# A change to a kernel

A Trainium2 kernel in raw Bass. Each change is traced through the code before it is run; then its result is given, and at the end why.

## The inputs

From the reference program:

~~~python
kernel_name = 'mk_prb_d1_jaxref_r8_8d8976'
~~~

The reference program's inputs, by name, type and shape:

~~~text
L0_attn_x: float32 [16, 256, 128]
L0_attn_Wq: float32 [1024, 128]
L0_attn_Wk: float32 [1024, 128]
L0_attn_Wv: float32 [1024, 128]
L0_attn_Wa: float32 [1024, 128]
L0_attn_ba: float32 [1024]
L0_attn_Wb: float32 [16, 128]
L0_attn_bb: float32 [16]
L0_attn_Wg: float32 [16, 128]
L0_attn_bg: float32 [16]
L0_attn_WaR: float32 [1024, 128]
L0_attn_baR: float32 [1024]
L0_attn_Wo: float32 [128, 1024]
L0_attn_ln_w: float32 [128]
L0_attn_ln_b: float32 [128]
L0_ffn_w1_w: float32 [512, 128]
L0_ffn_w1_s: float32 [512]
L0_ffn_w2_w: float32 [512, 128]
L0_ffn_w2_s: float32 [512]
L0_ffn_h1_w: float32 [512, 512]
L0_ffn_h1_s: float32 [512]
L0_ffn_h2_w: float32 [512, 512]
L0_ffn_h2_s: float32 [512]
L0_ffn_w3_w: float32 [128, 512]
L0_ffn_w3_s: float32 [128]
~~~

## The kernel

This version passes the check below. Parts that the changes do not touch are left out, as marked.

~~~python
import math
from contextlib import ExitStack
import numpy as np
import concourse.bass as bass
from concourse import mybir
F32 = mybir.dt.float32
I32 = mybir.dt.int32
ALU = mybir.AluOpType
ACT = mybir.ActivationFunctionType
AX = mybir.AxisListType
P = 128
B, T, DM = 16, 256, 128
H, DH = 16, 64
DI = H * DH
HID = 512
NBLK = B * T // P
QD = H // 4
NQ = B * QD
LAST = NQ - 1
C = 64
NCH = T // C
SUB = 32
MID = SUB // 2 - 1
BASE = 16
NM = 2 * NCH * 2
RING = 4
EPS = 1e-5
NORM_MIN2 = 1e-24
NORM_SHIFT = 20
EXP_MAX = 180.0
FFN_TOK = 512
GROUPS = B * T // FFN_TOK
LANE_STEPS = 2 * (BASE - 1) + 1
OPS = 6
LANE_W = BASE * SUB
LANE_RUN = LANE_W - BASE
WCOLS = 5 * 256
KF_S, QF_S, KP_S, KF_R, QF_R = range(5)
M_ID, M_BD, M_TRI, M_Z0, M_Z1 = 0, 128, 256, 448, 480
NCONST = 512
SEMAPHORES = {
    "ld_const": "constants loaded", "ld_x0": "x of the first group loaded", "ld_x": "x of the other groups loaded",
    "ld_up": "weights and scales of FFN's first layer loaded", "ld_h1": "those of the second", "ld_h2": "those of the third", "ld_w3": "those of the last",
    "ld_small": "norm's affine, beta's, gamma's and the decays' biases, beta's and gamma's weights loaded",
    "dve_link": "VectorE's last step of the norms", "consts_set": "VectorE's small constants", "root_set": "ScalarE's first root",
    "stat_ready": "variances (first group, other groups, second norm)", "rstd_sq": "deviations", "xn_ready": "normed rows",
    "xnT_ps": "four norm tiles turned in PSUM", "xnT_sb": "they are in SBUF",
    "bg_ps": "beta's and gamma's products of 32 chunks", "bg_add": "their biases added", "bg_ready": "beta and gamma in place", "nba": "negated decay biases",
    "up_ps": "up and gate products of 128 hidden units", "silu_sb": "silu of the gate", "h1_sb": "hidden layer 1",
    "g1_ps": "products of layer 2", "g1_sb": "their gelu", "g2_ps": "products of layer 3", "g2_sb": "their gelu",
# ... lines 51 to 90 left out
def delta_rule_layer(nc, x, win, woT, wbg_in, bbg_in, nb_in, lnw, lnb,
                     w1T, w2T, h1T, h2T, w3T, s1, s2, sh1, sh2, s3, consts, out):
    ctx = ExitStack()
    with ctx:
        def sb(name, cols, dt=F32, rows=P):
            return ctx.enter_context(nc.sbuf_tensor(name, [rows, cols], dt))
        bank = [ctx.enter_context(nc.psum_tensor(f"bank{i}", [P, 512], F32)) for i in range(8)]
        s = {name: ctx.enter_context(nc.semaphore(name)) for name in SEMAPHORES}
# ... lines 99 to 108 left out
        def v3(ap, a):
            return ap.rearrange("p (a c) -> p a c", a=a)
        def v4(ap, a, b):
            return ap.rearrange("p (a b c) -> p a b c", a=a, b=b)
        block = ctx.enter_context(nc.Block())
        with ExitStack() as px:
            def sx(name, cols):
                return px.enter_context(nc.sbuf_tensor(name, [P, cols], F32))
# ... lines 117 to 119 left out
        def ring(name, n, cols):
            return [sb(f"{name}{i}", cols) for i in range(n)]
        AS = ring("AS", 3, NCH * 2 * 3 * C)
        AR = ring("AR", 3, NCH * 2 * 2 * C)
        rst = sb("rst", 2 * T)
        XF = sb("XF", NM * C)
        lane_x = sb("lane_x", LANE_W)
        lane_id = sb("lane_id", BASE * BASE)
        wt = sb("wt", WCOLS)
        wo = sb("wo", 2 * DM)
        ea = sb("ea", 4 * T)
        with ExitStack() as pa:
            def sa(name, cols):
                return pa.enter_context(nc.sbuf_tensor(name, [P, cols], F32))
            bsum = sa("bsum", 16 * NQ)
            xnT = sa("xnT", B * T)
            st = sa("st", 4 * NBLK)
            w1 = sa("w1", HID)
            w2 = sa("w2", HID)
            hw1 = sa("hw1", 4 * HID)
            hw2 = sa("hw2", 4 * HID)
            w3 = sa("w3", 4 * DM)
            sc = sa("sc", 16)
            s3b = sa("s3b", DM)
            silu = sa("silu", 4 * FFN_TOK)
            hA = sa("hA", 4 * FFN_TOK)
            hB = sa("hB", 4 * FFN_TOK)
            dn = sa("dn", FFN_TOK)
        with ExitStack() as pb:
            def sbb(name, cols, rows=P):
                return pb.enter_context(nc.sbuf_tensor(name, [rows, cols], F32))
            def ringb(name, n, cols):
                return [sbb(f"{name}{i}", cols) for i in range(n)]
            q = sbb("q", 2 * T)
            n2 = sbb("n2", 2 * T)
            kn = sbb("kn", 2 * T)
            ksq = kn
            ea1 = sbb("ea1", 2 * (T - C))
            dk = sbb("dk", 4 * T + 2 * T + NM)
            cum = sbb("cum", 4 * T)
            erel = sbb("erel", 4 * T)
            ek = sbb("ek", 4 * T + 2 * T + NM)
            efull = sbb("efull", 4 * (T - C))
            Kt = sbb("Kt", NM * 96)
            kend = sbb("kend", 4 * (T - C))
            kq = sbb("kq", 5 * 2 * T)
            KQF = ringb("KQF", RING, 5 * 2 * (T - C))
            dec = ringb("dec", RING, NM)
            vt = ringb("vt", RING, 2 * T)
            kendT = ringb("kendT", 3, 4 * (T - C))
            lane_n = sbb("lane_n", LANE_W)
            lane_t = sbb("lane_t", 64)
            Zf = ringb("Zf", 2, NM * C)
            P0 = dk
            Xc = sbb("Xc", NM * SUB)
            P1 = Xc
            Sst = ringb("Sst", 2, P)
            Rst = ringb("Rst", 2, P)
            wS = ringb("wS", 2, P)
            yS = ringb("yS", 2, P)
            wR = ringb("wR", 2, P)
            yR = ringb("yR", 2, P)
            rS = ringb("rS", 2, P)
            oS = sbb("oS", 2 * T)
        n_dram = nc.dram_tensor("n_dram", (2, 4, NM, SUB, SUB), F32).ap()
        x_dram = nc.dram_tensor("x_dram", (2, 4, NM, SUB, SUB), F32).ap()
        PA0, PA1, PR0, PR1, IV, SB, RB, OB = bank
        hd = [slice(h * DH, (h + 1) * DH) for h in range(2)]
        def kqf(n, kind, p, c):
            o = (kind * 2 + p) * (T - C) + (c - 1) * C
            return KQF[n % RING][:, o:o + C]
        def prod(n, y, c, p, kind):
            o = ((c * 2 + p) * (3 - y) + kind) * C
            return (AS, AR)[y][n % 3][:, o:o + C]
        def zf(n, y, c, p):
            m = y * 2 * NCH + c * 2 + p
            return Zf[n % 2][:, m * C:(m + 1) * C]
        def pc(t, p):
            return t[:, p * DH:(p + 1) * DH]
        def on(n):
            return 0 <= n <= LAST
        def need(eng, name, value):
            if value > 0:
                eng.wait_ge(s[name], value)
        @block.sync
        def _(sp):
            def tiles(t, lo, hi):
                return t[:, lo * DM:hi * DM].rearrange("p (n m) -> p n m", n=hi - lo), x[lo * P:hi * P, :].rearrange("(n p) m -> p n m", p=P)
            sp.dma_start(*tiles(xa, 0, 4)).then_inc(s["ld_x0"], 16)
            sp.dma_start(w1[:, :], w1T).then_inc(s["ld_up"], 16)
            sp.dma_start(sc[:, 0:4], s1).then_inc(s["ld_up"], 16)
            sp.dma_start(sc[:, 4:8], s2).then_inc(s["ld_up"], 16)
            sp.dma_start(v3(hw1[:, :], 4), h1T.rearrange("(k p) n -> p k n", p=P)).then_inc(s["ld_h1"], 16)
            sp.dma_start(sc[:, 8:12], sh1).then_inc(s["ld_h1"], 16)
            sp.dma_start(v3(hw2[:, :], 4), h2T.rearrange("(k p) n -> p k n", p=P)).then_inc(s["ld_h2"], 16)
            sp.dma_start(sc[:, 12:16], sh2).then_inc(s["ld_h2"], 16)
            sp.dma_start(v3(w3[:, :], 4), w3T.rearrange("(k p) n -> p k n", p=P)).then_inc(s["ld_w3"], 16)
            sp.dma_start(s3b[:, :], s3.partition_broadcast(P)).then_inc(s["ld_w3"], 16)
            sp.dma_start(lnp[:, 0:1], lnw).then_inc(s["ld_small"], 16)
            sp.dma_start(lnp[:, 1:2], lnb).then_inc(s["ld_small"], 16)
# ... lines 220 to 225 left out
            def load_weights(n):
                need(sp, "v_ps", n)
                sp.dma_start(wt[:, :], win[(n // B) * P:(n // B + 1) * P, :]).then_inc(s["w_loaded"], 16)
            def load_wo(n):
                need(sp, "out_ps", n)
                sp.dma_start(v3(wo[:, :], 2), woT[(n // B) * 2 * P:(n // B + 1) * 2 * P, :].rearrange("(p r) m -> r p m", p=2)).then_inc(s["wo_loaded"], 16)
# ... lines 232 to 264 left out
            def store(n):
                b = n % B
                need(sp, "acc_add", n + 1)
                sp.dma_start(out[b * T:(b + 1) * T, :].rearrange("(n p) m -> p n m", p=P), v3(acc[:, b * T:(b + 1) * T], 2)).then_inc(s["stored"], 16)
            def body(k):
                b = on(k + 2)
                if b:
                    blocks_out(k + 2, 0)
                    blocks_out(k + 2, 1)
                    lanes_in(k + 2)
                    lanes_out(k + 2)
                if on(k + 5) and (k + 5) % B == 0:
                    load_weights(k + 5)
                if on(k + 1) and (k + 1) % B == 0:
                    load_wo(k + 1)
                if on(k - 1) and k - 1 >= (QD - 1) * B:
                    store(k - 1)
# ... lines 282 to 286 left out
        def _(pe):
# ... lines 288 to 296 left out
            def turn_xn(gr):
                pe.wait_ge(s["xn_ready"], 1 if gr == 0 else 2)
                turn(gr, xc, gr)
            def turn_xh(gr):
                pe.wait_ge(s["xn_ready"], 3)
                turn(8 + gr, sq, gr)
            def beta_gamma(half):
                pe.wait_ge(s["xnT_sb"], 16)
                pe.wait_ge(s["ld_small"], 16 * 6)
                if half:
                    pe.wait_ge(s["bg_add"], 1)
                for n in range(half * 32, half * 32 + 32):
                    for h in range(2):
                        ins = pe.matmul(bank[7][hd[h], (n % 32) * 16:(n % 32 + 1) * 16], xhT[:, n * C:(n + 1) * C], wbg[:, h * H:(h + 1) * H], start=True, stop=True)
                ins.then_inc(s["bg_ps"], 1)
            def first_layer(g):
                if g == 0:
                    pe.wait_ge(s["ld_up"], 16 * 4)
                pe.wait_ge(s["xnT_sb"], g + 1)
                for o in range(4):
                    n = 4 * g + o
                    if n >= 2:
                        pe.wait_ge(s["h1_sb"], n - 1)
                    tok = xnT[:, g * FFN_TOK:(g + 1) * FFN_TOK]
                    pe.matmul(bank[2 * (o % 2)][:, :], w1[:, o * P:(o + 1) * P], tok, start=True, stop=True)
                    pe.matmul(bank[2 * (o % 2) + 1][:, :], w2[:, o * P:(o + 1) * P], tok, start=True, stop=True).then_inc(s["up_ps"], 1)
            def second_layer(g):
                if g == 0:
                    pe.wait_ge(s["ld_h1"], 16 * 2)
                for o in range(4):
                    if o < 2 and g:
                        pe.wait_ge(s["g2_sb"], 4 * g - 2 + o + 1)
                    if o >= 2:
                        pe.wait_ge(s["g1_sb"], 4 * g + o - 1)
                    for k in range(4):
                        if o == 0:
                            pe.wait_ge(s["h1_sb"], 4 * g + k + 1)
                        ins = pe.matmul(bank[4 + o % 2][:, :], hw1[:, k * HID + o * P:k * HID + (o + 1) * P], hA[:, k * FFN_TOK:(k + 1) * FFN_TOK], start=(k == 0), stop=(k == 3))
                    ins.then_inc(s["g1_ps"], 1)
            def third_layer(g):
                if g == 0:
                    pe.wait_ge(s["ld_h2"], 16 * 2)
                for o in range(4):
                    pe.wait_ge(s["g1_sb"], 4 * g + 3 + (o > 0))
                    if o >= 2:
                        pe.wait_ge(s["g2_sb"], 4 * g + o - 1)
                    for k in range(4):
                        if o == 0 and k == 3:
                            pe.wait_ge(s["g1_sb"], 4 * g + 4)
                        ins = pe.matmul(bank[4 + o % 2][:, :], hw2[:, k * HID + o * P:k * HID + (o + 1) * P], hB[:, k * FFN_TOK:(k + 1) * FFN_TOK], start=(k == 0), stop=(k == 3))
                    ins.then_inc(s["g2_ps"], 1)
            def last_layer(g):
                if g == 0:
                    pe.wait_ge(s["ld_w3"], 16 * 2)
                else:
                    pe.wait_ge(s["down_used"], g)
                for tb in range(4):
                    for k in range(4):
                        if tb == 0:
                            pe.wait_ge(s["g2_sb"], 4 * g + k + 1)
                        ins = pe.matmul(bank[6][:, tb * P:(tb + 1) * P], hA[:, k * FFN_TOK + tb * P:k * FFN_TOK + (tb + 1) * P], w3[:, k * DM:(k + 1) * DM], start=(k == 0), stop=(k == 3))
                ins.then_inc(s["down_ps"], 1)
            turn_xn(0)
            for g in range(GROUPS):
                first_layer(g)
                if 1 <= g <= 2:
                    turn_xn(3 * g - 1)
                elif 3 <= g <= 5:
                    turn_xh(3 * g - 9)
                elif g == 6:
                    beta_gamma(1)
                second_layer(g)
                if 1 <= g <= 2:
                    turn_xn(3 * g)
                elif 3 <= g <= 5:
                    turn_xh(3 * g - 8)
                third_layer(g)
                if g <= 2:
                    turn_xn(3 * g + 1)
                elif 3 <= g <= 4:
                    turn_xh(3 * g - 7)
                elif g == 5:
                    beta_gamma(0)
                last_layer(g)
            pe.wait_ge(s["ffn_added"], GROUPS)
            pe.wait_ge(s["bg_add"], 2)
            def xh(n):
                return xhT[:, (n % B) * T:(n % B + 1) * T]
            def wcol(kind, p):
                return wt[:, kind * 256 + p * P:kind * 256 + (p + 1) * P]
            def project_kq(n):
                need(pe, "w_loaded", (n // B + 1) * 16)
                need(pe, "kT_sb", 2 * (n - 1))
                need(pe, "kn", n)
                need(pe, "vt_sb", n)
                for p in range(2):
                    ins = pe.matmul(PA0[:, p * T:(p + 1) * T], wcol(1, p), xh(n), start=True, stop=True)
                ins.then_inc(s["k_ps"], 1)
                for p in range(2):
                    ins = pe.matmul(PA1[:, p * T:(p + 1) * T], wcol(0, p), xh(n), start=True, stop=True)
                ins.then_inc(s["q_ps"], 1)
            def project_a(n):
                need(pe, "q_sb", n + 1)
                for p in range(2):
                    ins = pe.matmul(PA1[:, p * T:(p + 1) * T], wcol(2, p), xh(n), start=True, stop=True)
                ins.then_inc(s["a_ps"], 1)
            def norms(n):
                need(pe, "k_sq", n + 1)
                need(pe, "er_sb", n + 1)
                pe.matmul(PA1[:, :], cst[:, M_BD:M_BD + P], ksq[:, :], start=True, stop=True).then_inc(s["n2_ps"], 1)
            def project_r(n):
                need(pe, "ea_sb", n + 1)
                for p in range(2):
                    ins = pe.matmul(PA1[:, p * T:(p + 1) * T], wcol(3, p), xh(n), start=True, stop=True)
                ins.then_inc(s["r_ps"], 1)
            def project_v(n):
                need(pe, "n2_cl", n + 1)
                for c in range(NCH):
                    for h in range(2):
                        ins = pe.matmul(PA1[hd[h], c * P:(c + 1) * P], xh(n)[:, c * C:(c + 1) * C], wt[:, 4 * 256 + h * P:4 * 256 + (h + 1) * P],
                                        start=True, stop=True)
                ins.then_inc(s["v_ps"], 1)
            def turn_kend(n):
                need(pe, "kend", n + 1)
                need(pe, "kn", min(n + 2, NQ))
                need(pe, "vt_sb", min(n + 2, NQ))
                for y in range(2):
                    for m in range(6):
                        for h in range(2):
                            ins = pe.matmul((PA0, PA1)[y][hd[h], m * DH:(m + 1) * DH], kend[hd[h], (y * 6 + m) * C:(y * 6 + m + 1) * C],
                                            ident[hd[h], hd[h]], start=True, stop=True)
                    ins.then_inc(s["kT_ps"], 1)
            def products(n, g):
                y, chunks = (0, (g,)) if g < NCH else (1, (2 * (g - NCH), 2 * (g - NCH) + 1))
                kinds, kq_first = (3, 0) if y == 0 else (2, 3)
                dst = (PR0, PR1)[g % 2]
                need(pe, "kp", n + 1)
                need(pe, "qq", n + 1)
                need(pe, "kdiag", n + 1)
                need(pe, "kfar", n + 1)
                need(pe, "pr_sb", OPS * n + g - 1)
                for ci, c in enumerate(chunks):
                    for p in range(2):
                        m = (y * 2 + p) * NCH + c
                        o = (ci * 2 + p) * kinds * C
                        for i in range(2):
                            for h in range(2):
                                rhs = v3(kq[hd[h], :], 5)[:, kq_first:kq_first + kinds, p * T + c * C + i * SUB:p * T + c * C + (i + 1) * SUB]
                                ins = pe.matmul(v3(dst[hd[h], o:o + kinds * C], kinds)[:, :, i * SUB:(i + 1) * SUB],
                                                Kt[hd[h], m * 96 + i * SUB:m * 96 + i * SUB + C], rhs, start=True, stop=True)
                ins.then_inc(s["pr_ps"], 1)
# ... lines 448 to 460 left out
            def level0_zd(n):
                need(pe, "p0_sb", n + 1)
                need(pe, "zt", n + 1)
                for m in range(NM):
                    for h in range(2):
                        ins = pe.matmul(IV[hd[h], m * SUB:(m + 1) * SUB], P0[hd[h], m * C:(m + 1) * C],
                                        v4(Zf[n % 2][hd[h], :], NM, 2)[:, m, :, BASE:], start=True, stop=True)
                ins.then_inc(s["zd0"], 1)
# ... lines 469 to 508 left out
            def s_s(n, c):
                need(pe, "sy_sb", 4 * n + c + 1)
                need(pe, "kT_sb", 2 * n + 2)
                for p in range(2):
                    for h in range(2):
                        o = (p * 3 + c) * C
                        ins = pe.matmul(SB[hd[h], 2 * P + p * DH:2 * P + (p + 1) * DH], kendT[n % 3][hd[h], o:o + C], pc(yS[c % 2], p)[hd[h], :],
                                        start=True, stop=True)
                ins.then_inc(s["ss_ps"], 1)
# ... lines 518 to 669 left out
                if d:
                    s_o(k, 0)
                    s_y(k, 1)
                if e:
                    project_out(k - 1)
                if d:
                    s_s(k, 1)
                if b:
                    products(k + 2, 5)
            for k in range(-3, LAST + 3):
                body(k)
        @block.vector
        def _(dve):
            chain = [0]
            def link(ins):
                chain[0] += 1
                ins.then_inc(s["dve_link"], 1)
                dve.wait_ge(s["dve_link"], chain[0])
            def norm(i, src, cen, tmp, dst, lo, hi):
                def n3(t):
                    return t[:, lo * DM:hi * DM].rearrange("p (n m) -> p n m", n=hi - lo)
                def bc(col):
                    return col.unsqueeze(2).to_broadcast([P, hi - lo, DM])
# ... lines 693 to 697 left out
                link(dve.tensor_reduce(var, n3(tmp), axis=AX.X, op=ALU.add))
                dve.tensor_scalar(var, var, 1.0 / DM, None, ALU.mult).then_inc(s["stat_ready"], 1)
                dve.wait_ge(s["rstd_sq"], i + 1)
                link(dve.reciprocal(rstd, std))
                dve.tensor_tensor(n3(dst), n3(cen), bc(rstd), ALU.mult).then_inc(s["xn_ready"], 1)
            def hidden(g):
                for o in range(4):
                    n = 4 * g + o
                    dve.wait_ge(s["silu_sb"], n + 1)
                    if g:
                        dve.wait_ge(s["down_ps"], g)
                    dve.scalar_tensor_tensor(out=hA[:, o * FFN_TOK:(o + 1) * FFN_TOK], in0=bank[2 * (o % 2) + 1][:, :], scalar=sc[:, 4 + o:5 + o],
                                             in1=silu[:, o * FFN_TOK:(o + 1) * FFN_TOK], op0=ALU.mult, op1=ALU.mult).then_inc(s["h1_sb"], 1)
            def add_bias(half):
                dve.wait_ge(s["ld_small"], 16 * 6)
                dve.wait_ge(s["bg_ps"], half + 1)
                dve.tensor_tensor(v3(bsum[:, half * 512:(half + 1) * 512], 32), v3(bank[7][:, :], 32),
                                  bbg[:, :].unsqueeze(1).to_broadcast([P, 32, 4 * QD]), ALU.add).then_inc(s["bg_add"], 1)
            def add_ffn(g):
                dve.wait_ge(s["ld_w3"], 16 * 2)
                dve.wait_ge(s["down_ps"], g + 1)
                dve.tensor_tensor(v3(dn[:, :], 4), v3(bank[6][:, :], 4), s3b[:, :].unsqueeze(1).to_broadcast([P, 4, DM]), ALU.mult).then_inc(s["down_used"], 1)
                dve.wait_ge(s["down_used"], g + 1)
                dve.wait_ge(s["acc_init"], 1)
                av = acc[:, g * FFN_TOK:(g + 1) * FFN_TOK]
                dve.tensor_tensor(av, av, dn[:, :], ALU.add).then_inc(s["ffn_added"], 1)
            dve.memset(small[:, 0:1], 1.0)
            dve.memset(small[:, 1:2], 0.5 * NORM_SHIFT * math.log(2.0))
# ... lines 726 to 729 left out
            for g in range(GROUPS):
# ... lines 731 to 735 left out
                    dve.tensor_tensor(acc[:, :], xa[:, :], xc[:, :], ALU.add).then_inc(s["acc_init"], 1)
                elif g == 1:
                    dve.wait_ge(s["acc_init"], 1)
                    norm(2, xc, sq, xa, sq, 0, NBLK)
                    dve.wait_ge(s["ld_small"], 16 * 6)
                    dve.tensor_scalar(nba[:, :], nba[:, :], -1.0, None, ALU.mult).then_inc(s["nba"], 1)
                elif g == 6:
                    add_bias(0)
                    add_bias(1)
                add_ffn(g)
            dve.wait_ge(s["ffn_added"], GROUPS)
            dve.wait_ge(s["bg_ready"], 1)
            dve.wait_ge(s["ready"], 1)
            cum_m = cum[:, :].rearrange("p (m i t) -> p m i t", m=NM, i=2)
            def clamp_s(n):
                need(dve, "ea_sb", n + 1)
                dve.tensor_scalar(ea[:, 0:2 * T], ea[:, 0:2 * T], EXP_MAX, None, ALU.min).then_inc(s["cl_s"], 1)
            def clamp_r(n):
                need(dve, "er_sb", n + 1)
                dve.tensor_scalar(ea[:, 2 * T:], ea[:, 2 * T:], EXP_MAX, None, ALU.min).then_inc(s["cl_r"], 1)
            def clamp_norms(n):
                need(dve, "n2_ps", n + 1)
                need(dve, "kn", n)
                dve.tensor_scalar(n2[:, :], PA1[:, :], NORM_MIN2, None, ALU.max).then_inc(s["n2_cl"], 1)
            def norm_k(n):
                need(dve, "rn_sb", n + 1)
                need(dve, "kfull", n)
                need(dve, "kfar", n)
                dve.tensor_tensor(kn[:, :], PA0[:, :], n2[:, :], ALU.mult).then_inc(s["kn"], 1)
            def running_sums(n, y):
                need(dve, ("ls_sb", "lr_sb")[y], n + 1)
                if y == 0:
                    need(dve, "e_full", n)
                    need(dve, "dfar", n)
                o = slice(y * 2 * T, (y + 1) * 2 * T)
                dve.tensor_tensor_scan(cum[:, o], rst[:, :], dk[:, o], 0.0, ALU.mult, ALU.add).then_inc(s["cum"], 1)
            def from_anchors(n):
                need(dve, "cum", 2 * n + 2)
                cv = cum[:, :].rearrange("p (g t) -> p g t", t=SUB)
                dve.tensor_tensor(dk[:, 0:4 * T].rearrange("p (g t) -> p g t", t=SUB), cv,
                                  cv[:, :, MID:MID + 1].to_broadcast([P, 2 * NM, SUB]), ALU.subtract).then_inc(s["dm"], 1)
            def both(t):
                return t[:, :].unsqueeze(1).to_broadcast([P, 2, 2 * T])
            def scale_blocks(n, y):
                need(dve, "pr_sb", OPS * n + (NCH, OPS)[y])
                nv = (AS, AR)[y][n % 3][:, :].rearrange("p (c r k t) -> p c r k t", c=NCH, r=2, t=C)[:, :, :, 0, :]
                bv = betas[:, n * NM + y * 8:n * NM + y * 8 + 8].rearrange("p (r c) -> p c r", r=2).unsqueeze(3).to_broadcast([P, NCH, 2, C])
                dve.tensor_tensor(nv, nv, bv, ALU.mult).then_inc(s["n_sb"], 1)
# ... lines 784 to 791 left out
            def operands_k(n):
                need(dve, "e_rel", n + 1)
                need(dve, "kn", n + 1)
                need(dve, "pr_ps", OPS * n)
                dve.tensor_tensor(v3(kq[:, :], 5)[:, 0:4:3, :], v3(erel[:, :], 2), both(kn), ALU.mult).then_inc(s["kk"], 1)
            def operands_q(n):
                need(dve, "e_rel", n + 1)
                need(dve, "q_sb", n + 1)
                need(dve, "pr_ps", OPS * n)
                dve.tensor_tensor(v3(kq[:, :], 5)[:, 1:5:3, :], v3(erel[:, :], 2), both(q), ALU.mult).then_inc(s["qq"], 1)
            def operands_prev(n):
                need(dve, "kk", n + 1)
                kv = v3(kq[:, :], 5)
                dve.scalar_tensor_tensor(out=kv[:, 2], in0=ea[:, 0:2 * T], scalar=1.0, in1=kv[:, 0], op0=ALU.add, op1=ALU.mult).then_inc(s["kp"], 1)
# ... lines 806 to 814 left out
            def turn_inverse(n):
                need(dve, "x_in", (n + 1) * 4 * 16)
                need(dve, "ry_ps", 4 * (n - 1))
                dve.transpose(Zf[n % 2][:, :], XF[:, :]).then_inc(s["zt"], 1)
            def level0(n):
                need(dve, "zd0", n + 1)
                need(dve, "zt", n + 1)
                mask = v3(cst[:, M_Z0:M_Z0 + SUB].bitcast(I32), 2).unsqueeze(1).to_broadcast([P, NM, 2, BASE])
                src = v4(IV[:, :], NM, 2)
                zv = Zf[n % 2][:, :].rearrange("p (m i e t) -> p m i e t", m=NM, i=2, e=2)[:, :, :, 1, :]
                dve.copy_predicated(zv, mask, src).then_inc(s["z0"], 1)
            def turn_level0(n):
                need(dve, "z0", n + 1)
                need(dve, "nx1", n)
                dve.transpose(v3(Xc[:, :], NM), v3(Zf[n % 2][:, :], NM)[:, :, 0:SUB]).then_inc(s["xc"], 1)
            def level1(n):
                need(dve, "zd1", n + 1)
                mask = cst[:, M_Z1:M_Z1 + SUB].bitcast(I32).unsqueeze(1).to_broadcast([P, NM, SUB])
                dve.copy_predicated(v3(Zf[n % 2][:, :], NM)[:, :, SUB:], mask, v3(IV[:, :], NM)).then_inc(s["z1"], 1)
            def s_right(n, c):
                need(dve, "sw_ps", 3 * n + c)
                dve.tensor_tensor(wS[c % 2][:, :], vt[n % RING][:, c * P:(c + 1) * P], SB[:, 0:P], ALU.subtract).then_inc(s["sw_sb"], 1)
# ... lines 837 to 847 left out
            def s_clip(n, c):
                need(dve, "sp_ps", 4 * n + c + 1)
                left = SB[:, 3 * P:4 * P]
                dve.tensor_tensor(left, vt[n % RING][:, c * P:(c + 1) * P], left, ALU.subtract).then_inc(s["sr_sub"], 1)
                need(dve, "sr_sub", 4 * n + c + 1)
                dve.tensor_scalar(rS[c % 2][:, :], left, 1.0, -1.0, ALU.min, ALU.max).then_inc(s["r_sb"], 1)
            def r_right(n, c):
                need(dve, "rw_ps", 3 * n + c)
                need(dve, "r_sb", 4 * n + c + 1)
                dve.tensor_tensor(wR[c % 2][:, :], rS[c % 2][:, :], RB[:, 0:P], ALU.subtract).then_inc(s["rw_sb"], 1)
            def r_state(n, c):
                need(dve, "rs_ps", 3 * n + c + 1)
                if c == 0:
                    dve.tensor_copy(Rst[1][:, :], RB[:, 2 * P:3 * P]).then_inc(s["rs_sb"], 1)
                else:
                    need(dve, "rs_sb", 3 * n + c)
                    need(dve, "e_full", n + 1)
                    for p in range(2):
                        o = (2 + p) * NCH + c
                        ins = dve.scalar_tensor_tensor(out=pc(Rst[(c + 1) % 2], p), in0=pc(Rst[c % 2], p), scalar=dec[n % RING][:, o:o + 1],
                                                       in1=RB[:, 2 * P + p * DH:2 * P + (p + 1) * DH], op0=ALU.mult, op1=ALU.add)
                    ins.then_inc(s["rs_sb"], 1)
            def s_solved(n, c):
                need(dve, "sy_ps", 4 * n + c + 1)
                bv = betas[:, n * NM + 0 + c:n * NM + 0 + c + 5:4]
                dve.tensor_tensor(v3(yS[c % 2][:, :], 2), v3(SB[:, P:2 * P], 2), bv.unsqueeze(2).to_broadcast([P, 2, DH]), ALU.mult).then_inc(s["sy_sb"], 1)
            def r_solved(n, c):
                need(dve, "ry_ps", 4 * n + c + 1)
                bv = betas[:, n * NM + 8 + c:n * NM + 8 + c + 5:4]
                dve.tensor_tensor(v3(yR[c % 2][:, :], 2), v3(RB[:, P:2 * P], 2), bv.unsqueeze(2).to_broadcast([P, 2, DH]), ALU.mult).then_inc(s["ry_sb"], 1)
            def add_out(n):
                need(dve, "out_ps", n + 1)
                need(dve, "acc_add", n)
                t = acc[:, (n % B) * T:(n % B + 1) * T]
                dve.tensor_tensor(t, t, IV[:, 0:T], ALU.add).then_inc(s["acc_add"], 1)
# ... lines 883 to 960 left out
                    clamp_r(k + 3)
                    clamp_norms(k + 3)
                if e:
                    s_solved(k - 1, 3)
                if a:
                    running_sums(k + 3, 0)
                    running_sums(k + 3, 1)
                if e:
                    r_state(k - 1, 2)
            for k in range(-3, LAST + 3):
                body(k)
        @block.gpsimd
        def _(pool):
            def far(n):
                need(pool, "cum", 2 * n + 2)
                need(pool, "e_k", n)
                cm = v3(cum[:, :], NM)
                anchor = cm[:, :, SUB + MID:SUB + MID + 1]
                pool.tensor_tensor(v3(dk[:, 4 * T:6 * T], NM), cm[:, :, 0:SUB], anchor.to_broadcast([P, NM, SUB]), ALU.subtract)
                pool.tensor_tensor(v3(dk[:, 6 * T:], NM), anchor, cm[:, :, C - 1:C], ALU.subtract).then_inc(s["dfar"], 1)
            def against_state(n):
# ... lines 982 to 987 left out
                ef = v4(efull[:, :], 2, 2)
                def late(t):
                    return v3(t[:, :], 2)[:, :, C:].unsqueeze(1).to_broadcast([P, 2, 2, T - C])
                pool.tensor_tensor(kv[:, KF_S:KF_R + 1:3], ef, late(kn), ALU.mult).then_inc(s["kf"], 1)
                pool.tensor_tensor(kv[:, QF_S:QF_R + 1:3], ef, late(q), ALU.mult)
                need(pool, "kf", n + 1)
                need(pool, "ea1", n + 1)
                pool.tensor_tensor(kv[:, KP_S], v3(ea1[:, :], 2), kv[:, KF_S], ALU.mult).then_inc(s["kfull"], 1)
            def far_half(n):
                need(pool, "e_k", n + 1)
                need(pool, "kn", n + 1)
                need(pool, "pr_ps", OPS * n)
                need(pool, "kend", n)
                pool.tensor_tensor(v4(Kt[:, :], 2, 8)[:, :, :, SUB:2 * SUB], v4(ek[:, 4 * T:6 * T], 2, 8),
                                   v3(kn[:, :], 8)[:, :, 0:SUB].unsqueeze(1).to_broadcast([P, 2, 8, SUB]), ALU.mult).then_inc(s["kfar"], 1)
            def small_inverses(n):
                L = P
# ... lines 1005 to 1009 left out
                for m in range(BASE - 1):
# ... lines 1011 to 1016 left out
                    pool.tensor_tensor(xv[:, m + 1:, 0:m + 1], xv[:, m + 1:, 0:m + 1], tv, ALU.subtract).then_inc(s["lane_step"], 1)
            def body(k):
                a, l = on(k + 3), on(k + 1)
                if l:
                    small_inverses(k + 1)
                if a:
                    far(k + 3)
                    against_state(k + 3)
                    far_half(k + 3)
# ... lines 1026 to 1030 left out
            pool.wait_ge(s["xnT_ps"], 16)
            for t in [lane_id, lane_x, XF]:
                pool.memset(t[:, :], 0.0)
            pool.drain().then_inc(s["zeroed"], 1)
            pool.wait_ge(s["zeroed"], 1)
            pool.memset(rst[:, 0:2 * T:C], 0.0)
            pool.memset(lane_id[:, 0:BASE * BASE:BASE + 1], 1.0)
            pool.drain().then_inc(s["ready"], 1)
            pool.wait_ge(s["ready"], 1)
            pool.wait_ge(s["ffn_added"], GROUPS)
            pool.wait_ge(s["bg_ready"], 1)
            for k in range(-3, LAST + 3):
                body(k)
        @block.scalar
        def _(act):
            act.dma_start(cst[:, :], consts).then_inc(s["ld_const"], 16)
            act.dma_start(w2[:, :], w2T).then_inc(s["ld_up"], 16)
            act.dma_start(xa[:, 4 * DM:].rearrange("p (n m) -> p n m", n=NBLK - 4), x[4 * P:, :].rearrange("(n p) m -> p n m", p=P)).then_inc(s["ld_x"], 16)
            act.wait_ge(s["consts_set"], 1)
            act.activation(small[:, 3:4], small[:, 2:3], ACT.Sqrt, bias=small[:, 2:3]).then_inc(s["root_set"], 1)
            def roots(i, lo, hi):
                act.wait_ge(s["stat_ready"], i + 1)
                act.activation(st[:, 2 * NBLK + lo:2 * NBLK + hi], st[:, NBLK + lo:NBLK + hi], ACT.Sqrt, bias=small[:, 2:3]).then_inc(s["rstd_sq"], 1)
            def keep_xn(gr):
                act.wait_ge(s["xnT_ps"], gr + 1)
                act.activation(xnT[:, gr * 512:(gr + 1) * 512], bank[7][:, :], ACT.Copy).then_inc(s["xnT_sb"], 1)
            def keep_xh(gr):
                act.wait_ge(s["ld_small"], 16 * 6)
                act.wait_ge(s["xnT_ps"], 8 + gr + 1)
                act.activation(xhT[:, gr * 512:(gr + 1) * 512], bank[7][:, :], ACT.Identity, scale=lnp[:, 0:1], bias=lnp[:, 1:2]).then_inc(s["xnT_sb"], 1)
            def squash(half):
                act.wait_ge(s["bg_add"], half + 1)
                src = bsum[:, half * 512:(half + 1) * 512].rearrange("p (b c g r) -> p g b c r", b=B // 2, c=NCH, g=QD)
                dst = betas[:, :].rearrange("p (g b r c) -> p g b c r", g=QD, b=B, r=4)
                for g in range(QD):
                    ins = act.activation(dst[:, g, half * (B // 2):(half + 1) * (B // 2)], src[:, g], ACT.Sigmoid)
                if half:
                    ins.then_inc(s["bg_ready"], 1)
            def silus(g):
                for o in range(4):
                    act.wait_ge(s["up_ps"], 4 * g + o + 1)
                    act.activation(silu[:, o * FFN_TOK:(o + 1) * FFN_TOK], bank[2 * (o % 2)][:, :], ACT.Silu, scale=sc[:, o:o + 1]).then_inc(s["silu_sb"], 1)
            def gelus(g, layer):
                for o in range(4):
                    act.wait_ge(s[("g1_ps", "g2_ps")[layer]], 4 * g + o + 1)
                    act.activation((hB, hA)[layer][:, o * FFN_TOK:(o + 1) * FFN_TOK], bank[4 + o % 2][:, :], ACT.Gelu,
                                   scale=sc[:, 8 + 4 * layer + o:9 + 4 * layer + o]).then_inc(s[("g1_sb", "g2_sb")[layer]], 1)
                    if g < 2 and layer == 1 and o == g:
                        roots(g + 1, *((4, NBLK) if g == 0 else (0, NBLK)))
            roots(0, 0, 4)
            keep_xn(0)
            act.wait_ge(s["ld_up"], 16 * 4)
            for g in range(GROUPS):
                silus(g)
                if 1 <= g <= 2:
                    keep_xn(3 * g - 1)
                elif 3 <= g <= 5:
                    keep_xh(3 * g - 9)
                if g == 0:
                    act.wait_ge(s["ld_h1"], 16 * 2)
                gelus(g, 0)
                if 1 <= g <= 2:
                    keep_xn(3 * g)
                elif 3 <= g <= 5:
                    keep_xh(3 * g - 8)
                elif g >= 6:
                    squash(g - 6)
                if g == 0:
                    act.wait_ge(s["ld_h2"], 16 * 2)
                gelus(g, 1)
                if g <= 2:
                    keep_xn(3 * g + 1)
                elif 3 <= g <= 4:
                    keep_xh(3 * g - 7)
            act.wait_ge(s["ffn_added"], GROUPS)
            act.wait_ge(s["ready"], 1)
            act.wait_ge(s["nba"], 1)
            def squares(n):
                need(act, "k_ps", n + 1)
                for name in ("kfull", "kfar", "kdiag", "kk"):
                    need(act, name, n)
                act.activation(ksq[:, :], PA0[:, :], ACT.Square).then_inc(s["k_sq"], 1)
            def copy_q(n):
                need(act, "q_ps", n + 1)
                need(act, "qq", n)
                need(act, "kfull", n)
                act.activation(q[:, :], PA1[:, :], ACT.Copy).then_inc(s["q_sb"], 1)
            def gate(n, y):
                need(act, ("a_ps", "r_ps")[y], n + 1)
                if y == 0:
                    need(act, "kp", n)
                    need(act, "kfull", n)
                for p in range(2):
                    col = (n // B) * 4 + y * 2 + p
                    ins = act.activation(ea[:, (y * 2 + p) * T:(y * 2 + p + 1) * T], PA1[:, p * T:(p + 1) * T], ACT.Exp, scale=-1.0, bias=nba[:, col:col + 1])
                ins.then_inc(s[("ea_sb", "er_sb")[y]], 1)
            def gate_inverse(n):
                need(act, "cl_s", n + 1)
                need(act, "kfull", n)
                act.activation(v3(ea1[:, :], 2), v3(ea[:, 0:2 * T], 2)[:, :, C:], ACT.Identity, bias=small[:, 0:1]).then_inc(s["ea1"], 1)
            def log_decay(n, y):
                need(act, ("cl_s", "cl_r")[y], n + 1)
                need(act, "zd0", n - 2)
                o = slice(y * 2 * T, (y + 1) * 2 * T)
                act.activation(dk[:, o], ea[:, o], ACT.Ln, bias=small[:, 0:1]).then_inc(s[("ls_sb", "lr_sb")[y]], 1)
            def norms(n):
                need(act, "n2_cl", n + 1)
                act.activation(n2[:, :], n2[:, :], ACT.Ln, scale=float(2 ** NORM_SHIFT)).then_inc(s["rn_ln"], 1)
                need(act, "rn_ln", n + 1)
                act.activation(n2[:, :], n2[:, :], ACT.Exp, scale=-0.5, bias=small[:, 1:2]).then_inc(s["rn_sb"], 1)
            def copy_v(n):
                need(act, "v_ps", n + 1)
                need(act, "sr_sub", 4 * (n - RING + 1))
                act.activation(vt[n % RING][:, :], PA1[:, :], ACT.Copy).then_inc(s["vt_sb"], 1)
            def from_begin(n):
                need(act, "cum", 2 * n + 2)
                need(act, "kfull", n)
                need(act, "ss_sb", 3 * (n - RING + 1))
                need(act, "rs_sb", 3 * (n - RING + 1))
                act.activation(dec[n % RING][:, :], v3(cum[:, :], NM)[:, :, C - 1], ACT.Exp, scale=-1.0)
                act.activation(v3(efull[:, :], 4), v3(cum[:, :], 4)[:, :, C:], ACT.Exp, scale=-1.0).then_inc(s["e_full"], 1)
            def from_anchor(n):
                need(act, "dm", n + 1)
                need(act, "kp", n)
                need(act, "qq", n)
                act.activation(erel[:, :], dk[:, 0:4 * T], ACT.Exp, scale=-1.0).then_inc(s["e_rel"], 1)
            def to_anchor(n):
                need(act, "dm", n + 1)
                need(act, "dfar", n + 1)
                need(act, "kdiag", n)
                need(act, "kend", n)
                act.activation(ek[:, :], dk[:, :], ACT.Exp).then_inc(s["e_k"], 1)
# ... lines 1163 to 1172 left out
            def copy_kend(n):
                need(act, "rs_ps", 3 * (n - 2))
                for y in range(2):
                    need(act, "kT_ps", 2 * n + y + 1)
                    act.activation(kendT[n % 3][:, y * 2 * (T - C):(y + 1) * 2 * (T - C)], (PA0, PA1)[y][:, 0:2 * (T - C)], ACT.Copy).then_inc(s["kT_sb"], 1)
            def level0(n):
                need(act, "nx0", n + 1)
                need(act, "e_k", min(n + 3, NQ))
                need(act, "e_rel", min(n + 3, NQ))
                act.activation(v4(P0[:, 0:NM * C], NM, 2)[:, :, :, 0:BASE], v4(IV[:, :], NM, 2), ACT.Copy, scale=-1.0).then_inc(s["p0_sb"], 1)
            def level1(n):
                need(act, "nx1", n + 1)
                act.activation(P1[:, :], IV[:, :], ACT.Copy, scale=-1.0).then_inc(s["p1_sb"], 1)
            def copy_out(n):
                need(act, "o_ps", n + 1)
                need(act, "out_ps", n)
                act.activation(oS[:, :].rearrange("p (r c t) -> p c r t", r=2, c=NCH), v4(OB[:, :], NCH, 2), ACT.Copy).then_inc(s["o_sb"], 1)
            def body(k):
                a, b, l, d, e, f = on(k + 3), on(k + 2), on(k + 1), on(k), on(k - 1), on(k - 2)
                if b:
                    log_decay(k + 2, 0)
                    log_decay(k + 2, 1)
                if e:
                    level1(k - 1)
                if b:
                    norms(k + 2)
                if f:
                    copy_out(k - 2)
                if b:
                    copy_v(k + 2)
                    from_begin(k + 2)
                if l:
                    to_end(k + 1)
                if b:
                    from_anchor(k + 2)
                    gate_inverse(k + 2)
                if l:
                    copy_kend(k + 1)
                if b:
                    to_anchor(k + 2)
                if a:
                    copy_q(k + 3)
                if d:
                    level0(k)
                if a:
                    gate(k + 3, 0)
                    squares(k + 3)
                    gate(k + 3, 1)
            for k in range(-3, LAST + 3):
                body(k)
def kernel(**inputs):
    import concourse.bacc as _bacc
    from concourse import mybir as _mybir
    from concourse.bass_utils import run_bass_kernel_spmd as _run
    a = {k.removeprefix("L0_"): np.asarray(w) for k, w in inputs.items()}
    arrays = {
        "x": a["attn_x"].reshape(B * T, DM),
        "win": np.concatenate(
            [a[f"attn_{w}"].reshape(QD, 4 * DH, DM).transpose(0, 2, 1) for w in ("Wq", "Wk", "Wa", "WaR")]
            + [a["attn_Wv"].reshape(QD, 2, 2, DH, DM).transpose(0, 4, 2, 1, 3).reshape(QD, DM, 4 * DH)], axis=2).reshape(QD * DM, WCOLS),
        "woT": a["attn_Wo"].T,
        "wbg": np.stack([a["attn_Wb"], a["attn_Wg"]]).reshape(2, QD, 2, 2, DM).transpose(4, 3, 1, 0, 2).reshape(DM, 2 * H),
        "bbg": np.stack([a["attn_bb"], a["attn_bg"]]).reshape(2, QD, 2, 2).transpose(3, 1, 0, 2).reshape(2, 4 * QD),
        "nb": np.stack([a["attn_ba"].reshape(QD, 2, P), a["attn_baR"].reshape(QD, 2, P)], axis=1).transpose(3, 0, 1, 2).reshape(P, 4 * QD),
        "lnw": a["attn_ln_w"].reshape(DM, 1), "lnb": a["attn_ln_b"].reshape(DM, 1),
        "w1T": a["ffn_w1_w"].T, "w2T": a["ffn_w2_w"].T, "h1T": a["ffn_h1_w"].T, "h2T": a["ffn_h2_w"].T,
        "w3T": a["ffn_w3_w"].T,
        **{n: a[k].reshape(HID // P, P).T for n, k in (("s1", "ffn_w1_s"), ("s2", "ffn_w2_s"), ("sh1", "ffn_h1_s"), ("sh2", "ffn_h2_s"))},
        "s3": a["ffn_w3_s"],
        "consts": constant_tiles().reshape(P, NCONST),
    }
    nc = _bacc.Bacc("TRN2", target_bir_lowering=False, num_devices=1)
    feed, args = {}, []
    for name, w in arrays.items():
        w = np.ascontiguousarray(w)
        feed[f"in_{name}"] = w
        args.append(nc.dram_tensor(f"in_{name}", w.shape, _mybir.dt.from_np(w.dtype), kind="ExternalInput").ap())
    out = nc.dram_tensor("out_y", (B * T, DM), F32, kind="ExternalOutput").ap()
    delta_rule_layer(nc, *args, out)
    r = _run(nc, [feed], core_ids=[0])
    return r.results[0]["out_y"].reshape(B, T, DM)
~~~

## The check

Each version is built for the chip and then run in the instruction-level simulator with its race detector on. The run must end, and the outputs must be finite and agree with the reference within bounds. A version can fail by a data race, a semaphore race, a deadlock, NaN or inf, wrong values, a read of memory that it has not written, or a refusal by the build. The simulator fills memory that was never written with NaN and refuses most reads of bytes that still belong to an earlier tile. The race detector takes semaphore waits and drains, with what follows from them, as order. Queue order serves between TensorE's matmuls and transposes, except in the row-tile case below; on another engine it does not order a compute instruction's write after an earlier compute instruction's read, whatever the distance. It also counts as data races, when nothing orders them, two engines on one PSUM bank and 32-partition quadrant, reads included; two matmuls from different row tiles of one tiling mode into one bank and quadrant; and two Pool instructions in which different Q7 cores both read or both write the same 16 partitions, the cores being counted from each operand's start partition. A wait on an engine's compute instruction covers its earlier compute instructions. Most reads of SBUF or PSUM bytes last written under another tensor's name are refused, padding included.

## Change 1, to the kernel above

~~~diff
--- before.py
+++ after.py
@@ -38,6 +38,7 @@
 KF_S, QF_S, KP_S, KF_R, QF_R = range(5)
 M_ID, M_BD, M_TRI, M_Z0, M_Z1 = 0, 128, 256, 448, 480
 NCONST = 512
+LATE_COLS = 2 * 10 * (T - C) + 2 * T + 2 * 4 * (T - C) + 2 * NM * C + NM * SUB + 14 * P + 2 * T
 SEMAPHORES = {
     "ld_const": "constants loaded", "ld_x0": "x of the first group loaded", "ld_x": "x of the other groups loaded",
     "ld_up": "weights and scales of FFN's first layer loaded", "ld_h1": "those of the second", "ld_h2": "those of the third", "ld_w3": "those of the last",
@@ -131,25 +132,43 @@
         with ExitStack() as pa:
             def sa(name, cols):
                 return pa.enter_context(nc.sbuf_tensor(name, [P, cols], F32))
-            bsum = sa("bsum", 16 * NQ)
-            xnT = sa("xnT", B * T)
-            st = sa("st", 4 * NBLK)
-            w1 = sa("w1", HID)
-            w2 = sa("w2", HID)
             hw1 = sa("hw1", 4 * HID)
             hw2 = sa("hw2", 4 * HID)
             w3 = sa("w3", 4 * DM)
-            sc = sa("sc", 16)
-            s3b = sa("s3b", DM)
-            silu = sa("silu", 4 * FFN_TOK)
             hA = sa("hA", 4 * FFN_TOK)
             hB = sa("hB", 4 * FFN_TOK)
             dn = sa("dn", FFN_TOK)
+            s3b = sa("s3b", DM)
+            sc = sa("sc", 16)
+            w1 = sa("w1", HID)
+            w2 = sa("w2", HID)
+            st = sa("st", 4 * NBLK)
+            behind = sa("behind", LATE_COLS - (8 * HID + 4 * DM + 9 * FFN_TOK + DM + 16 + 2 * HID + 4 * NBLK))
+            bsum = sa("bsum", 16 * NQ)
+            xnT = sa("xnT", B * T)
+            silu = sa("silu", 4 * FFN_TOK)
         with ExitStack() as pb:
             def sbb(name, cols, rows=P):
                 return pb.enter_context(nc.sbuf_tensor(name, [rows, cols], F32))
             def ringb(name, n, cols):
                 return [sbb(f"{name}{i}", cols) for i in range(n)]
+            KQF_late = [sbb(f"KQF{i}", 10 * (T - C)) for i in (2, 3)]
+            vt_late = [sbb("vt3", 2 * T)]
+            kendT_late = ringb("kendT", 2, 4 * (T - C))
+            Zf = ringb("Zf", 2, NM * C)
+            Xc = sbb("Xc", NM * SUB)
+            P1 = Xc
+            Sst = ringb("Sst", 2, P)
+            Rst = ringb("Rst", 2, P)
+            wS = ringb("wS", 2, P)
+            yS = ringb("yS", 2, P)
+            wR = ringb("wR", 2, P)
+            yR = ringb("yR", 2, P)
+            rS = ringb("rS", 2, P)
+            oS = sbb("oS", 2 * T)
+            KQF = ringb("KQF", 2, 10 * (T - C)) + KQF_late
+            vt = ringb("vt", 3, 2 * T) + vt_late
+            kendT = ringb("kendT_first", 1, 4 * (T - C)) + kendT_late
             q = sbb("q", 2 * T)
             n2 = sbb("n2", 2 * T)
             kn = sbb("kn", 2 * T)
@@ -163,24 +182,10 @@
             Kt = sbb("Kt", NM * 96)
             kend = sbb("kend", 4 * (T - C))
             kq = sbb("kq", 5 * 2 * T)
-            KQF = ringb("KQF", RING, 5 * 2 * (T - C))
             dec = ringb("dec", RING, NM)
-            vt = ringb("vt", RING, 2 * T)
-            kendT = ringb("kendT", 3, 4 * (T - C))
             lane_n = sbb("lane_n", LANE_W)
             lane_t = sbb("lane_t", 64)
-            Zf = ringb("Zf", 2, NM * C)
             P0 = dk
-            Xc = sbb("Xc", NM * SUB)
-            P1 = Xc
-            Sst = ringb("Sst", 2, P)
-            Rst = ringb("Rst", 2, P)
-            wS = ringb("wS", 2, P)
-            yS = ringb("yS", 2, P)
-            wR = ringb("wR", 2, P)
-            yR = ringb("yR", 2, P)
-            rS = ringb("rS", 2, P)
-            oS = sbb("oS", 2 * T)
         n_dram = nc.dram_tensor("n_dram", (2, 4, NM, SUB, SUB), F32).ap()
         x_dram = nc.dram_tensor("x_dram", (2, 4, NM, SUB, SUB), F32).ap()
         PA0, PA1, PR0, PR1, IV, SB, RB, OB = bank
@@ -359,6 +364,8 @@
             turn_xn(0)
             for g in range(GROUPS):
                 first_layer(g)
+                if g == GROUPS - 1:
+                    break
                 if 1 <= g <= 2:
                     turn_xn(3 * g - 1)
                 elif 3 <= g <= 5:
@@ -378,8 +385,24 @@
                 elif g == 5:
                     beta_gamma(0)
                 last_layer(g)
-            pe.wait_ge(s["ffn_added"], GROUPS)
+            pe.wait_ge(s["h1_sb"], 4 * GROUPS)
             pe.wait_ge(s["bg_add"], 2)
+            pe.wait_ge(s["down_used"], GROUPS - 1)
+            def late_second(o):
+                for k in range(4):
+                    ins = pe.matmul(bank[4 + o][:, :], hw1[:, k * HID + o * P:k * HID + (o + 1) * P], hA[:, k * FFN_TOK:(k + 1) * FFN_TOK], start=(k == 0), stop=(k == 3))
+                ins.then_inc(s["g1_ps"], 1)
+            def late_third(o):
+                pe.wait_ge(s["g1_sb"], 4 * GROUPS)
+                for k in range(4):
+                    ins = pe.matmul(bank[4 + o][:, :], hw2[:, k * HID + o * P:k * HID + (o + 1) * P], hB[:, k * FFN_TOK:(k + 1) * FFN_TOK], start=(k == 0), stop=(k == 3))
+                ins.then_inc(s["g2_ps"], 1)
+            def late_last(tb):
+                pe.wait_ge(s["g2_sb"], 4 * GROUPS)
+                for k in range(4):
+                    ins = pe.matmul(bank[6][:, tb * P:(tb + 1) * P], hA[:, k * FFN_TOK + tb * P:k * FFN_TOK + (tb + 1) * P], w3[:, k * DM:(k + 1) * DM], start=(k == 0), stop=(k == 3))
+                if tb == 3:
+                    ins.then_inc(s["down_ps"], 1)
             def xh(n):
                 return xhT[:, (n % B) * T:(n % B + 1) * T]
             def wcol(kind, p):
@@ -676,7 +699,30 @@
                     s_s(k, 1)
                 if b:
                     products(k + 2, 5)
-            for k in range(-3, LAST + 3):
+            for n, late in ((0, late_second), (1, late_third), (2, None)):
+                if n == 2:
+                    turn_kend(0)
+                project_kq(n)
+                if late:
+                    late(0)
+                project_a(n)
+                if late:
+                    late(1)
+                project_r(n)
+                if late:
+                    late(2)
+                norms(n)
+                if late:
+                    late(3)
+                project_v(n)
+                if n:
+                    for g in range(OPS):
+                        products(n - 1, g)
+                        if n == 1 and g == 1:
+                            for tb in range(4):
+                                late_last(tb)
+            pe.wait_ge(s["ffn_added"], GROUPS)
+            for k in range(0, LAST + 3):
                 body(k)
         @block.vector
         def _(dve):
@@ -742,8 +788,9 @@
                 elif g == 6:
                     add_bias(0)
                     add_bias(1)
-                add_ffn(g)
-            dve.wait_ge(s["ffn_added"], GROUPS)
+                if g < GROUPS - 1:
+                    add_ffn(g)
+            dve.wait_ge(s["h1_sb"], 4 * GROUPS)
             dve.wait_ge(s["bg_ready"], 1)
             dve.wait_ge(s["ready"], 1)
             cum_m = cum[:, :].rearrange("p (m i t) -> p m i t", m=NM, i=2)
@@ -967,7 +1014,12 @@
                     running_sums(k + 3, 1)
                 if e:
                     r_state(k - 1, 2)
-            for k in range(-3, LAST + 3):
+            body(-3)
+            body(-2)
+            add_ffn(GROUPS - 1)
+            for k in range(-1, LAST + 3):
+                if k == 0:
+                    dve.wait_ge(s["ffn_added"], GROUPS)
                 body(k)
         @block.gpsimd
         def _(pool):
@@ -1037,9 +1089,11 @@
             pool.memset(lane_id[:, 0:BASE * BASE:BASE + 1], 1.0)
             pool.drain().then_inc(s["ready"], 1)
             pool.wait_ge(s["ready"], 1)
-            pool.wait_ge(s["ffn_added"], GROUPS)
+            pool.wait_ge(s["h1_sb"], 4 * GROUPS)
             pool.wait_ge(s["bg_ready"], 1)
             for k in range(-3, LAST + 3):
+                if k == -1:
+                    pool.wait_ge(s["ffn_added"], GROUPS)
                 body(k)
         @block.scalar
         def _(act):
@@ -1088,13 +1142,16 @@
                     keep_xh(3 * g - 9)
                 if g == 0:
                     act.wait_ge(s["ld_h1"], 16 * 2)
+                if g == GROUPS - 1:
+                    squash(1)
+                    break
                 gelus(g, 0)
                 if 1 <= g <= 2:
                     keep_xn(3 * g)
                 elif 3 <= g <= 5:
                     keep_xh(3 * g - 8)
-                elif g >= 6:
-                    squash(g - 6)
+                elif g == 6:
+                    squash(0)
                 if g == 0:
                     act.wait_ge(s["ld_h2"], 16 * 2)
                 gelus(g, 1)
@@ -1102,9 +1159,14 @@
                     keep_xn(3 * g + 1)
                 elif 3 <= g <= 4:
                     keep_xh(3 * g - 7)
-            act.wait_ge(s["ffn_added"], GROUPS)
+            act.wait_ge(s["h1_sb"], 4 * GROUPS)
             act.wait_ge(s["ready"], 1)
             act.wait_ge(s["nba"], 1)
+            def late_gelus(layer):
+                for o in range(4):
+                    act.wait_ge(s[("g1_ps", "g2_ps")[layer]], 4 * (GROUPS - 1) + o + 1)
+                    act.activation((hB, hA)[layer][:, o * FFN_TOK:(o + 1) * FFN_TOK], bank[4 + o][:, :], ACT.Gelu,
+                                   scale=sc[:, 8 + 4 * layer + o:9 + 4 * layer + o]).then_inc(s[("g1_sb", "g2_sb")[layer]], 1)
             def squares(n):
                 need(act, "k_ps", n + 1)
                 for name in ("kfull", "kfar", "kdiag", "kk"):
@@ -1218,7 +1280,13 @@
                     gate(k + 3, 0)
                     squares(k + 3)
                     gate(k + 3, 1)
-            for k in range(-3, LAST + 3):
+            body(-3)
+            late_gelus(0)
+            body(-2)
+            late_gelus(1)
+            body(-1)
+            act.wait_ge(s["ffn_added"], GROUPS)
+            for k in range(0, LAST + 3):
                 body(k)
 def kernel(**inputs):
     import concourse.bacc as _bacc
~~~

### Trace

1. Hunks in order.
   - `LATE_COLS` is added.
   - The `pa` tensors are reordered with a filler `behind`. The `pb` tensors are reordered, with `KQF`, `vt` and `kendT` split into late and early slots.
   - PE leaves the FFN after `first_layer(7)`. It then waits for `h1_sb` 32, `bg_add` 2 and `down_used` 7. `late_second`, `late_third` and `late_last` use banks 4 to 7.
   - PE bodies -3 to -1 become an explicit loop over n = 0, 1, 2, followed by a wait for `ffn_added` 8.
   - VectorE postpones `add_ffn(7)` until after `body(-2)`.
   - Pool starts on `h1_sb` 32 and waits for `ffn_added` 8 at k = -1.
   - ScalarE runs `squash(1)` after `silus(7)`, breaks, and puts `late_gelus(0)` and `late_gelus(1)` after bodies -3 and -2. It waits for `ffn_added` 8 before body 0.

2. Space, late side: KQF2 and KQF3 take 3840 columns, vt3 512, two kendT 1536, Zf 2048, Xc 512, fourteen 128-column state tiles 1792 and oS 512. The sum is 10752, which equals `LATE_COLS`. On the FFN side, hw1, hw2, w3, hA, hB, dn, s3b, sc, w1, w2 and st sum to 10512, so `behind` has 240 columns, a positive count. After column 10752 come bsum (to 11776), xnT (to 15872) and silu (to 17920). The `pb` total stays at 30240 columns, above `pa`, so the peak does not grow. The names KQF0 to 3, vt0 to 3, kendT0, kendT1 and kendT_first0 are distinct.

3. Which early `pb` tensors fall on released bytes? KQF0 and KQF1 are at 10752 to 14592, vt0 to vt2 to 16128, kendT_first to 16896, q to 17408 and n2 to 17920. All of these lie on bsum, xnT or silu. kn and everything after it lie past `pa`.
   - xnT is last read by `first_layer(7)`. Its `up_ps` 32 leads to `silu_sb` 32 and `h1_sb` 32.
   - silu is last read by `hidden(7)`, which increments `h1_sb` to 32.
   - bsum is last read by `squash(1)`, which increments `bg_ready`.
   
   Pool writes KQF0 over bsum after `bg_ready` and `h1_sb` 32. ScalarE writes q and vt after `h1_sb` 32 and never writes over bsum. VectorE writes n2 after its own wait for `h1_sb` 32, and a same-engine write after read on VectorE needs a wait or an explicit drain. All closed.

4. Does anything write the late region while the FFN still needs it? Ring indices: `KQF[n % 4]` for n = 0 and 1 is early. n = 2 belongs to Pool body -1, where `if k == -1: pool.wait_ge(s["ffn_added"], GROUPS)` stands first. `copy_v` n = 0, 1, 2 uses early vt, and vt3 comes in body 1. `copy_kend(0)` in body -1 writes `kendT[0]`, which is kendT_first. `copy_kend(1)` is in body 0, past ScalarE's wait. Apart from ScalarE's `level1`, which writes Xc as `P1` past that engine's wait, Zf, Xc, Sst and Rst are written by VectorE. Its calls in the body are partly left out. Even if `turn_inverse(0)` came in body -1, `add_ffn(7)` has already waited for `down_ps` 8, which covers every PE read of hA and hB; and the `g2_sb` 32 behind it covers ScalarE's writes of them. dn, at 8704 to 9216, is VectorE's own, and `dve.wait_ge(s["ffn_added"], GROUPS)` precedes body 0.

5. Banks of `late_second(o)`, banks 4, 5, 6, 7. Banks 4 and 5 were last read by `gelus(6, 1)`, and `last_layer(6)` waited for `g2_sb` 28. Bank 6 was read by `add_ffn(6)`, covered by `down_used` 7. Bank 7 was read by `add_bias(1)`, covered by `bg_add` 2. `late_third` overwrites them after `g1_sb` 32. `late_last` writes bank 6 after `g2_sb` 32. RB is bank 6 and is read by `add_ffn(7)`; PE waits for `ffn_added` 8 before body 0. Each accumulation group finishes inside its own bank or column range without another group open there. No collision.

6. hA and hB. `late_gelus(0)` writes hB after `g1_ps` 29, which follows PE's reads in `third_layer(6)`. `late_gelus(1)` writes hA after `g2_ps` 29, past all `late_second` reads. `late_second` reads hA after `h1_sb` 32. sc, s3b, w3, hw1 and hw2 keep their bytes until body 0 or Pool body -1. The dn write in `add_ffn(7)` follows the dn read in `add_ffn(6)` through the wait for `h1_sb` 32. Closed.

7. Deadlock, first trip. PE n = 0 issues `project_kq(0)`, second 0, `project_a(0)` (`q_sb` 1), second 1, `project_r(0)` (`ea_sb` 1), second 2, `norms(0)` (`k_sq` 1, `er_sb` 1), second 3 and `project_v(0)` (`n2_cl` 1). ScalarE body -3 has only `copy_q`, `gate`, `squares` and `gate`, all served. `late_gelus(0)` needs `g1_ps` 32, which comes before `project_v(0)`. VectorE body -3 ends in `running_sums(0, ...)`, which needs `ls_sb` from ScalarE body -2; `late_gelus(0)` does not depend on it.

8. Second trip. `project_kq(1)` needs `kn` 1 and `vt_sb` 1, from VectorE body -2 and ScalarE body -2. `late_third(0)` needs `g1_sb` 32, already past. `copy_q(1)`, `gate(1, 0)` and `squares(1)` need `qq`, `kp`, `kfull`, `kfar`, `kdiag` and `kk` at 1, the work of VectorE body -2 and Pool body -3. `norms(1)` follows `er_sb` 2, then third 3 gives `g2_ps` 32, so `late_gelus(1)` runs. VectorE body -2 ends with `running_sums(1, ...)`, needing `ls_sb` 2 from ScalarE body -1, which follows `late_gelus(1)`. No ring.

9. `late_last` stands after `products(0, 1)`. Products g = 0 and 1 need `pr_sb` of at most 0; g = 2 needs 1. If the masks of block 0 fall in VectorE body -1, they stand behind `add_ffn(7)`, which needs `down_ps` 8. That comes before `products(0, 2)` on PE, so no cycle. If they fall after the clamps in body -2, PE's `late_last` depends only on ScalarE and also proceeds. Were a mask of block 0 placed before `clamp_norms(1)`, `project_v(1)` would stall. Those VectorE lines are left out and nothing printed shows it.

10. Third trip. `turn_kend(0)` needs `kend` 1, `kn` 2 and `vt_sb` 2. `copy_v(1)` comes before `copy_kend(0)` on ScalarE, and `project_kq(2)` needs `kT_sb` 2, so `turn_kend(0)` rightly stands first. `norm_k(1)` is in VectorE body -1, past `add_ffn(7)`. `products(1, g)` ends the trip, as the printed body ends with `products(k + 2, 5)`. Could the original body -1 also hold a level-0 product for block 0? ScalarE's `level0(k)` is under `d`, first at k = 0, and writes P0 after `e_k` 3. `level0_zd(0)` therefore cannot be before body 0. `level0_nx` is left out.

11. SP's wait before its first `load_weights` is left out. The diff leaves SP alone, and `wt` lies outside `pa` and `pb`. Whether that wait is on the FFN is not printed; the verdict does not rest on it.

12. `squash(1)` moved earlier: it needs `bg_add` 2, from VectorE g = 6, which depends on PE's `beta_gamma(1)` at g = 6. Both precede `hidden(7)`. `ffn_added` reaches 8 only through `add_ffn(7)`, so every wait for 8 is served. `add_out` adds to acc after VectorE's wait at k = 0.

13. Weighing: no race, stale name or cycle is found in the printed lines. The riskiest new access is the early write of KQF, vt, q and n2 over bsum, xnT and silu, closed by the waits for `h1_sb` 32 and `bg_ready`. What remains open is the unprinted VectorE and PE body order. The forecast is a pass.

Verdict before the run: it passes the check (chance of passing: 84 in 100).

### Result

The version passed the check. It also gave the right result on a Trainium2 chip.

## Why change 1 passed

A near version read memory that it had not written, or went out of bounds:

~~~text
RuntimeError: Attempt to read data for sbuf tensor hA (id: 34) accessed memory that's potentially conflicting with
  - kendT0 (line 152, 
~~~

From that version to this one:

~~~diff
--- before.py
+++ after.py
@@ -39,5 +39,5 @@
 M_ID, M_BD, M_TRI, M_Z0, M_Z1 = 0, 128, 256, 448, 480
 NCONST = 512
-LATE_COLS = 2 * 10 * (T - C) + 2 * T + 3 * 4 * (T - C) + 2 * NM * C + NM * SUB + 14 * P + 2 * T
+LATE_COLS = 2 * 10 * (T - C) + 2 * T + 2 * 4 * (T - C) + 2 * NM * C + NM * SUB + 14 * P + 2 * T
 SEMAPHORES = {
     "ld_const": "constants loaded", "ld_x0": "x of the first group loaded", "ld_x": "x of the other groups loaded",
@@ -155,5 +155,5 @@
             KQF_late = [sbb(f"KQF{i}", 10 * (T - C)) for i in (2, 3)]
             vt_late = [sbb("vt3", 2 * T)]
-            kendT = ringb("kendT", 3, 4 * (T - C))
+            kendT_late = ringb("kendT", 2, 4 * (T - C))
             Zf = ringb("Zf", 2, NM * C)
             Xc = sbb("Xc", NM * SUB)
@@ -169,4 +169,5 @@
             KQF = ringb("KQF", 2, 10 * (T - C)) + KQF_late
             vt = ringb("vt", 3, 2 * T) + vt_late
+            kendT = ringb("kendT_first", 1, 4 * (T - C)) + kendT_late
             q = sbb("q", 2 * T)
             n2 = sbb("n2", 2 * T)
@@ -699,19 +700,26 @@
                 if b:
                     products(k + 2, 5)
-            for n, late in ((0, late_second), (1, late_third), (2, late_last)):
+            for n, late in ((0, late_second), (1, late_third), (2, None)):
                 if n == 2:
                     turn_kend(0)
                 project_kq(n)
-                late(0)
+                if late:
+                    late(0)
                 project_a(n)
-                late(1)
+                if late:
+                    late(1)
                 project_r(n)
-                late(2)
+                if late:
+                    late(2)
                 norms(n)
-                late(3)
+                if late:
+                    late(3)
                 project_v(n)
                 if n:
                     for g in range(OPS):
                         products(n - 1, g)
+                        if n == 1 and g == 1:
+                            for tb in range(4):
+                                late_last(tb)
             pe.wait_ge(s["ffn_added"], GROUPS)
             for k in range(0, LAST + 3):
@@ -1007,9 +1015,10 @@
                 if e:
                     r_state(k - 1, 2)
-            for k in range(-3, 0):
-                body(k)
+            body(-3)
+            body(-2)
             add_ffn(GROUPS - 1)
-            dve.wait_ge(s["ffn_added"], GROUPS)
-            for k in range(0, LAST + 3):
+            for k in range(-1, LAST + 3):
+                if k == 0:
+                    dve.wait_ge(s["ffn_added"], GROUPS)
                 body(k)
         @block.gpsimd
~~~

It holds because the last FFN group's operands are read before anything is written over them. The most fragile place is `copy_kend(0)`, which runs in ScalarE's `body(-1)`, before that engine's wait for `ffn_added`. Two things keep it right:
- `kendT = ringb("kendT_first", 1, 4 * (T - C)) + kendT_late` puts slot 0 at columns 16128 to 16896, on silu, dead since `h1_sb` 32.
- All four `late_last(tb)` calls stand in trip n = 1, ahead of `turn_kend(0)`. `copy_kend(0)` waits on `kT_ps`, so it follows those reads.

The near version had neither. Its `kendT0` began at column 4352, and, since the diff between the two leaves the FFN tensors before `behind` alone, it covered 4352 to 5120, over w3's end and hA's start at 4608. Its `late_last` ran in trip n = 2, after `project_kq(2)`, which waits for `kT_sb` 2, hence for both halves of `copy_kend(0)`. So hA was read after kendT0 was written, which the message names. The rule is the check's: most reads of bytes last written under another tensor's name are refused, this read of hA among them. Here the name kendT0 is `kendT[1]`, first written by `copy_kend(1)` in body 0, behind `act.wait_ge(s["ffn_added"], GROUPS)`.

The trace in hindsight. Step 4 decided it: `copy_kend(0)` uses kendT_first and `copy_kend(1)` stands past ScalarE's wait. Step 3 supplies the early slots' safety through `h1_sb` 32, and for KQF0 over bsum through `bg_ready`. The totals 10752, 10512, 240 and 30240 recount correctly. The trace missed that the order of `late_last` before `turn_kend(0)` protects hA a second time. Steps 8, 9 and 10 rest partly on left-out VectorE body lines, such as where `norm_k` and the masks stand. Step 11 leaves SP's wait open. The pass settles the doubts about deadlock in steps 9 to 11 for this program; the chip run gave right values too.

To carry over. When work on dying buffers is delayed into a pipeline's start, list every write to the tensors that reuse those bytes in the overlapped trips, ring slot by ring slot, and check that each follows the last delayed read through a wait.
